# Splitting and final add spread over ScalarE, GpSimd and VectorE, with PE warm-up, reordered first-product accumulation and bias loads on the GpSimd queue

A Trainium2 kernel in raw Bass, reviewed for correctness before it was run.

## The reference

~~~python
import numpy as np
import jax
import jax.numpy as jnp
def _softmax(x, axis=-1):
    return jax.nn.softmax(x, axis=axis)
def _gelu(x):
    return jax.nn.gelu(x, approximate=True)
def _silu(x):
    return jax.nn.silu(x)
def _sigmoid(x):
    return jax.nn.sigmoid(x)
def _layernorm(x, axis=-1, eps=1e-05):
    m = jnp.mean(x, axis=axis, keepdims=True)
    v = jnp.var(x, axis=axis, keepdims=True)
    return (x - m) / jnp.sqrt(v + eps)
def _scatter_add(tgt, idx, src, axis=0):
    return tgt.at[idx].add(src)
def _segment_sum(src, seg, n):
    return jax.ops.segment_sum(src, seg, n)
kernel_name = 'mk_adaln_ffn_d1_seqx_r4_0f001d'
def setup_inputs(seed: int=0):
    np.random.seed(seed)
    _w = jnp.asarray
    def _rec_inputs():
        import jax
        import jax.numpy as jnp
        _rk = jax.random.key(seed)
        x = -0.0003929 + 0.9999 * jax.random.normal(jax.random.fold_in(_rk, 1), (2, 1024, 256), jnp.float32)
        _lenS = 1024 - jax.random.randint(jax.random.fold_in(_rk, 7), (2,), 0, max(1, 1024 // 4) + 1, jnp.int32)
        _lenS2 = 1024 - jax.random.randint(jax.random.fold_in(_rk, 8), (2,), 0, max(1, 1024 // 4) + 1, jnp.int32)
        itok_B_0_63 = jax.random.randint(jax.random.fold_in(_rk, 11), (2,), 0, 64, jnp.int32)
        return (x, itok_B_0_63)
    x, itok_B_0_63 = _rec_inputs()
    def _L0_cond_setup():
        import jax, jax.numpy as jnp
        import numpy as np
        NUM_CATEGORIES = 64
        INPUT_DIM = 256
        HIDDEN_DIM = 256
        B = 64
        S = 64
        key = jax.random.key(seed)
        kx, kc, kw = jax.random.split(key, 3)
        x = jax.random.normal(kx, (B, S, INPUT_DIM), dtype=jnp.float32)
        cat_ids = jax.random.randint(kc, (B,), 0, NUM_CATEGORIES, dtype=jnp.int32)
        W = 0.02 * jax.random.normal(kw, (NUM_CATEGORIES, INPUT_DIM, HIDDEN_DIM), dtype=jnp.float32)
        b = jnp.zeros((NUM_CATEGORIES, HIDDEN_DIM), dtype=jnp.float32)
        return {'x': x, 'cat_ids': cat_ids, 'W': W, 'b': b}
    _L0_cond_all = _L0_cond_setup()
    _L0_cond_in = {k: v for k, v in _L0_cond_all.items() if k in ('W', 'b')}
    del _L0_cond_all
    def _L0_ffn_setup():
        import jax, jax.numpy as jnp
        import numpy as np
        INT8_MAX = 127.0
        def _absmax_scale(x, axes):
            amax = jnp.max(jnp.abs(x), axis=axes, keepdims=True)
            return jnp.maximum(amax, 1e-12) / INT8_MAX
        key = jax.random.key(seed)
        k1, k2 = jax.random.split(key)
        lhs = jax.random.normal(k1, (4, 2048, 256), dtype=jnp.float32)
        rhs = jax.random.normal(k2, (256, 256), dtype=jnp.float32)
        return {'lhs': lhs, 'rhs': rhs}
    _L0_ffn_all = _L0_ffn_setup()
    _L0_ffn_in = {k: v for k, v in _L0_ffn_all.items() if k in ('rhs',)}
    del _L0_ffn_all
    return {'x': x, 'itok_B_0_63': itok_B_0_63, 'L0_cond_W': _L0_cond_in['W'], 'L0_cond_b': _L0_cond_in['b'], 'L0_ffn_rhs': _L0_ffn_in['rhs']}
def reference(x, itok_B_0_63, L0_cond_W, L0_cond_b, L0_ffn_rhs):
    import jax
    import jax.numpy as jnp
    def _L0_cond_ref(x, cat_ids, W, b):
        import jax, jax.numpy as jnp
        import numpy as np
        NUM_CATEGORIES = 64
        INPUT_DIM = 256
        HIDDEN_DIM = 256
        B = 64
        S = 64
        selected_W = W[cat_ids]
        selected_b = b[cat_ids]
        out = jnp.einsum('bsd,bdh->bsh', x, selected_W) + selected_b[:, None, :]
        return out
    def _L0_ffn_ref(lhs, rhs):
        import jax, jax.numpy as jnp
        import numpy as np
        INT8_MAX = 127.0
        def _absmax_scale(x, axes):
            amax = jnp.max(jnp.abs(x), axis=axes, keepdims=True)
            return jnp.maximum(amax, 1e-12) / INT8_MAX
        lhs_scale = _absmax_scale(lhs, (2,))
        rhs_scale = _absmax_scale(rhs, (0,))
        q_lhs = jnp.clip(jnp.round(lhs / lhs_scale), -INT8_MAX, INT8_MAX).astype(jnp.int8)
        q_rhs = jnp.clip(jnp.round(rhs / rhs_scale), -INT8_MAX, INT8_MAX).astype(jnp.int8)
        acc = jax.lax.dot_general(q_lhs, q_rhs, (((2,), (0,)), ((), ())), preferred_element_type=jnp.int32)
        return acc.astype(jnp.float32) * lhs_scale * rhs_scale
    x = x + _L0_ffn_ref(_L0_cond_ref(x, itok_B_0_63, L0_cond_W, L0_cond_b), L0_ffn_rhs)
    return x
_drawn_inputs = setup_inputs
def setup_inputs(seed=0):
    import zlib
    import numpy as np
    out = dict(_drawn_inputs(seed))
    spreads = {'L0_cond_b': (0.0, 0.1)}
    factors = {}
    for name, (base, spread) in spreads.items():
        noise = np.random.default_rng([zlib.crc32(name.encode()), seed]).standard_normal(out[name].shape)
        drawn = base * np.exp(spread * noise) if base else spread * noise
        out[name] = jnp.asarray(drawn.astype(out[name].dtype))
    for name, factor in factors.items():
        out[name] = (out[name] * factor).astype(out[name].dtype)
    return out
~~~

## The kernel before

This version passed the check below.

~~~python
from contextlib import ExitStack
import concourse.bass as bass
from concourse import mybir
F32 = mybir.dt.float32
F32R = mybir.dt.float32r
F16 = mybir.dt.float16
BF16 = mybir.dt.bfloat16
I32 = mybir.dt.int32
ALU = mybir.AluOpType
ACT = mybir.ActivationFunctionType
AX_X = mybir.AxisListType.X
P = 128
INT8_MAX = 127.0
TINY = 1e-12
F16_BASE = 1536.0
F16_BASE_BITS = 0x6600
ROUND = 1.5 * 2.0**23 + F16_BASE_BITS
def adaln_ffn(nc, xt, cat, w, b, rhst, outt):
    groups, _, chunks, rows = xt.shape
    tiles = rows // P
    batches = cat.shape[1]
    cats, D, H = w.shape
    N = rhst.shape[0] * rhst.shape[1]
    per_batch = groups // batches
    hch = H // P
    assert D == chunks * P and N == D and tiles * H == 512
    H_BANKS, X_BUFS, T_BUFS, Q_BUFS, L_BUFS, Y_BUFS, F_BUFS, O_BUFS = 3, 3, 2, 2, 2, 2, 2, 3
    with ExitStack() as ctx:
        def sb(name, shape, dt):
            return ctx.enter_context(nc.sbuf_tensor(name, shape, dt))
        def psum(name, shape, dt):
            return ctx.enter_context(nc.psum_tensor(name, shape, dt))
        def sem(name):
            return ctx.enter_context(nc.semaphore(name))
        cat_sb = sb("cat_sb", [1, batches], I32)
        x = sb("x", [P, groups, chunks, rows], F32)
        x_hi = sb("x_hi", [P, X_BUFS, chunks, rows], F32R)
        x_lo = sb("x_lo", [P, X_BUFS, chunks, rows], F32R)
        wf = sb("wf", [P, batches, chunks, H], F32)
        w_hi = sb("w_hi", [P, batches, chunks, H], F32R)
        w_lo = sb("w_lo", [P, batches, chunks, H], F32R)
        bf = sb("bf", [64, batches, H], F32)
        b_parts = sb("b_parts", [64, batches, H], F32R)
        b_hi = sb("b_hi", [64, batches, H], F32R)
        ones_f = sb("ones_f", [64, P], F32)
        ones = sb("ones", [64, P], F32R)
        rt = sb("rt", [P, chunks, H], F32)
        rt_q = sb("rt_q", [P, chunks, H], F32)
        r_max = sb("r_max", [P, chunks], F32)
        rs = sb("rs", [P, chunks], F32)
        r_inv = sb("r_inv", [P, chunks], F32)
        qr = sb("qr", [P, hch, chunks, P], BF16)
        ident = sb("ident", [P, P], F32)
        ident16 = sb("ident16", [P, P], F16)
        h_max = sb("h_max", [P, groups, tiles], F32)
        ls = sb("ls", [P, groups, tiles], F32)
        h_inv = sb("h_inv", [P, groups, tiles], F32)
        hq = sb("hq", [P, T_BUFS, tiles, H], F32)
        qt = sb("qt", [P, Q_BUFS, hch, rows], BF16)
        lsb = sb("lsb", [P, L_BUFS, rows], F32)
        f = sb("f", [P, F_BUFS, chunks, rows], F32)
        o = sb("o", [P, O_BUFS, chunks, rows], F32)
        h_ps = [psum(f"h_ps{i}", [P, tiles, H], F32) for i in range(H_BANKS)]
        qt_ps = [psum(f"qt_ps{i}", [P, hch, rows], F16) for i in range(2)]
        l_ps = psum("l_ps", [P, rows], F32)
        y_ps = [psum(f"y_ps{i}", [P, chunks, rows], F32) for i in range(Y_BUFS)]
        r_ps = qt_ps[0][:, :, :].rearrange("p j (c q) -> p j c q", c=chunks)
        s_x = [sem(f"s_x{g}") for g in range(groups)]
        s_w = [sem(f"s_w{i}") for i in range(batches)]
        s_b = [sem(f"s_b{i}") for i in range(batches)]
        s_r = sem("s_r")
        s_out = [sem(f"s_out{i}") for i in range(O_BUFS)]
        zeroed = sem("zeroed")
        consts = sem("consts")
        ident16_done = sem("ident16_done")
        ones_done = sem("ones_done")
        bhi_done = sem("bhi_done")
        b_done = sem("b_done")
        whi_done = sem("whi_done")
        wlo_done = sem("wlo_done")
        xhi_done = sem("xhi_done")
        xlo_done = sem("xlo_done")
        r_stat = sem("r_stat")
        rq_done = sem("rq_done")
        rT_done = sem("rT_done")
        qr_done = sem("qr_done")
        h_done = sem("h_done")
        hmax_done = sem("hmax_done")
        ls_done = sem("ls_done")
        inv_done = sem("inv_done")
        hq_done = sem("hq_done")
        qT_done = sem("qT_done")
        qt_done = sem("qt_done")
        lT_done = sem("lT_done")
        lsb_done = sem("lsb_done")
        y_done = sem("y_done")
        f_done = sem("f_done")
        o_done = sem("o_done")
        block = ctx.enter_context(nc.Block())
        @block.sync
        def _(sp):
            ids = [sp.value_load(cat[0:1, i:i + 1], min_val=0, max_val=cats - 1) for i in range(batches)]
            for i in range(batches):
                wi = w[bass.ds(ids[i], 1), :, :].rearrange("a (p c) h -> (a p) c h", c=chunks)
                sp.dma_start(wf[:, i, :, :], wi).then_inc(s_w[i], 16)
                if i == 0:
                    sp.wait_ge(zeroed, 1)
                for k in (0, 32):
                    sp.dma_start(bf[k:k + 1, i, :], b[bass.ds(ids[i], 1), :]).then_inc(s_b[i], 16)
            for g in range(groups):
                sp.wait_ge(o_done, g + 1)
                sp.dma_start(outt[g], o[:, g % O_BUFS, :, :]).then_inc(s_out[g % O_BUFS], 16)
            for i in range(O_BUFS):
                sp.wait_ge(s_out[i], 16 * len(range(i, groups, O_BUFS)))
        @block.gpsimd
        def _(pool):
            nc.gpsimd.memset(bf[:], 0.0).then_inc(zeroed, 1)
            nc.gpsimd.memset(ones_f[:], 1.0).then_inc(consts, 1)
            nc.gpsimd.memset(ident[:], 0.0).then_inc(consts, 1)
            pool.wait_ge(consts, 2)
            nc.gpsimd.affine_select(out=ident[:], in_=ident[:], compare_op=ALU.not_equal, fill=1.0, base=0,
                                    pattern=[[-1, P]], channel_multiplier=1).then_inc(consts, 1)
            def add(g):
                pool.wait_ge(f_done, chunks * (g + 1))
                if g >= O_BUFS:
                    pool.wait_ge(s_out[g % O_BUFS], 16 * (g // O_BUFS))
                nc.gpsimd.tensor_tensor(o[:, g % O_BUFS, :, :], f[:, g % F_BUFS, :, :], x[:, g, :, :],
                                        ALU.add).then_inc(o_done, 1)
            for g in range(groups):
                add(g)
        @block.scalar
        def _(act):
            act.dma_start(x[:, 0, :, :], xt[0]).then_inc(s_x[0], 16)
            act.dma_start(rt[:, :, :], rhst).then_inc(s_r, 16)
            for g in range(1, groups):
                act.dma_start(x[:, g, :, :], xt[g]).then_inc(s_x[g], 16)
            def quantise(g):
                act.wait_ge(inv_done, g + 1)
                if g >= T_BUFS:
                    act.wait_ge(qT_done, g - T_BUFS + 1)
                for t in range(tiles):
                    nc.scalar.activation(hq[:, g % T_BUFS, t, :], h_ps[g % H_BANKS][:, t, :], ACT.Identity,
                                         scale=h_inv[:, g, t:t + 1], bias=ROUND).then_inc(hq_done, 1)
            def qt_out(g):
                act.wait_ge(qT_done, g + 1)
                if g >= Q_BUFS:
                    act.wait_ge(y_done, g - Q_BUFS + 1)
                nc.scalar.activation(qt[:, g % Q_BUFS, :, :], qt_ps[g % 2][:, :, :], ACT.Copy,
                                     bias=-F16_BASE).then_inc(qt_done, 1)
                act.wait_ge(lT_done, g + 1)
                if g >= L_BUFS:
                    act.wait_ge(f_done, chunks * (g - L_BUFS + 1))
                nc.scalar.copy(lsb[:, g % L_BUFS, :], l_ps[:, :]).then_inc(lsb_done, 1)
            for g in range(groups + 1):
                if g < groups:
                    quantise(g)
                if g >= 1:
                    qt_out(g - 1)
        @block.vector
        def _(dve):
            dve.wait_ge(consts, 3)
            nc.vector.tensor_copy(ident16[:], ident[:]).then_inc(ident16_done, 1)
            nc.vector.tensor_copy(ones[:], ones_f[:]).then_inc(ones_done, 1)
            def split_x(g):
                dve.wait_ge(s_x[g], 16)
                if g >= X_BUFS:
                    dve.wait_ge(h_done, g - X_BUFS + 1)
                hi = x_hi[:, g % X_BUFS, :, :]
                nc.vector.tensor_copy(hi, x[:, g, :, :]).then_inc(xhi_done, 1)
                dve.wait_ge(xhi_done, g + 1)
                nc.vector.tensor_tensor(x_lo[:, g % X_BUFS, :, :], x[:, g, :, :], hi.bitcast(F32),
                                        ALU.subtract).then_inc(xlo_done, 1)
            def split_w(i):
                dve.wait_ge(s_w[i], 16)
                nc.vector.tensor_copy(w_hi[:, i, :, :], wf[:, i, :, :]).then_inc(whi_done, 1)
                dve.wait_ge(whi_done, i + 1)
                nc.vector.tensor_tensor(w_lo[:, i, :, :], wf[:, i, :, :], w_hi[:, i, :, :].bitcast(F32),
                                        ALU.subtract).then_inc(wlo_done, 1)
            def split_b():
                for i in range(batches):
                    dve.wait_ge(s_b[i], 32)
                nc.vector.tensor_copy(b_hi[:], bf[:]).then_inc(bhi_done, 1)
                nc.vector.tensor_copy(b_parts[0:32], bf[0:32]).then_inc(b_done, 1)
                dve.wait_ge(bhi_done, 1)
                nc.vector.tensor_tensor(b_parts[32:64], bf[32:64], b_hi[32:64].bitcast(F32),
                                        ALU.subtract).then_inc(b_done, 1)
            def quantise_rhs():
                dve.wait_ge(s_r, 16)
                nc.vector.tensor_reduce(r_max[:], rt[:, :, :], AX_X, ALU.max,
                                        apply_absolute_value=True).then_inc(r_stat, 1)
                dve.wait_ge(r_stat, 1)
                nc.vector.tensor_scalar(rs[:], r_max[:], TINY, 1.0 / INT8_MAX, ALU.max, ALU.mult).then_inc(r_stat, 1)
                dve.wait_ge(r_stat, 2)
                nc.vector.reciprocal(r_inv[:], rs[:]).then_inc(r_stat, 1)
                dve.wait_ge(r_stat, 3)
                for c in range(chunks):
                    nc.vector.tensor_scalar(rt_q[:, c, :], rt[:, c, :], r_inv[:, c:c + 1], ROUND, ALU.mult,
                                            ALU.add).then_inc(rq_done, 1)
            def take_rhs():
                dve.wait_ge(rT_done, 1)
                nc.vector.tensor_scalar(qr[:, :, :, :], r_ps, -F16_BASE, None, ALU.add).then_inc(qr_done, 1)
            def scales(g):
                dve.wait_ge(h_done, g + 1)
                nc.vector.tensor_reduce(h_max[:, g, :], h_ps[g % H_BANKS][:, :, :], AX_X, ALU.max,
                                        apply_absolute_value=True).then_inc(hmax_done, 1)
                dve.wait_ge(hmax_done, g + 1)
                nc.vector.tensor_scalar(ls[:, g, :], h_max[:, g, :], TINY, 1.0 / INT8_MAX, ALU.max,
                                        ALU.mult).then_inc(ls_done, 1)
                dve.wait_ge(ls_done, g + 1)
                nc.vector.reciprocal(h_inv[:, g, :], ls[:, g, :]).then_inc(inv_done, 1)
            def dequantise(g):
                dve.wait_ge(y_done, g + 1)
                dve.wait_ge(lsb_done, g + 1)
                if g >= F_BUFS:
                    dve.wait_ge(o_done, g - F_BUFS + 1)
                for c in range(chunks):
                    nc.vector.scalar_tensor_tensor(out=f[:, g % F_BUFS, c, :], in0=y_ps[g % Y_BUFS][:, c, :],
                                                   scalar=rs[:, c:c + 1], in1=lsb[:, g % L_BUFS, :],
                                                   op0=ALU.mult, op1=ALU.mult).then_inc(f_done, 1)
            split_x(0)
            quantise_rhs()
            split_w(0)
            split_b()
            split_x(1)
            split_w(1)
            for g in range(groups + 2):
                if g < groups:
                    scales(g)
                if g == 0:
                    take_rhs()
                if g + 2 < groups:
                    split_x(g + 2)
                if g >= 2:
                    dequantise(g - 2)
        @block.tensor
        def _(pe):
            def first_product(g):
                i = g // per_batch
                h = h_ps[g % H_BANKS]
                k = g % X_BUFS
                if g == 0:
                    pe.wait_ge(ones_done, 1)
                    pe.wait_ge(b_done, 2)
                if g >= H_BANKS:
                    pe.wait_ge(hq_done, tiles * (g - H_BANKS + 1))
                bias = b_parts[:, i:i + 1, :].to_broadcast([64, tiles, H])
                nc.tensor.matmul(h[:, :, :], ones[:], bias, start=True, stop=False)
                pe.wait_ge(xhi_done, g + 1)
                pe.wait_ge(whi_done, i + 1)
                parts = [(x_hi, w_hi), (x_hi, w_lo), (x_lo, w_hi)]
                for n, (xp, wp) in enumerate(parts):
                    if n == 1:
                        pe.wait_ge(wlo_done, i + 1)
                    if n == 2:
                        pe.wait_ge(xlo_done, g + 1)
                    for t in range(tiles):
                        for c in range(chunks):
                            last = nc.tensor.matmul(h[:, t, :], xp[:, k, c, t * P:(t + 1) * P], wp[:, i, c, :],
                                                    start=False,
                                                    stop=(n == 2 and t == tiles - 1 and c == chunks - 1),
                                                    skip_group_check=False)
                last.then_inc(h_done, 1)
            def rhs_transposes():
                pe.wait_ge(rq_done, chunks)
                pe.wait_ge(ident16_done, 1)
                r16 = rt_q[:, :, :].bitcast(F16).rearrange("p c (h two) -> p c h two", two=2)
                for j in range(hch):
                    for c in range(chunks):
                        last = nc.tensor.transpose(r_ps[:, j, c, :], r16[:, c, j * P:(j + 1) * P, 0], ident16[:])
                last.then_inc(rT_done, 1)
            def transposes(g):
                q16 = hq[:, g % T_BUFS, :, :].bitcast(F16).rearrange("p t (h two) -> p t h two", two=2)
                if g == 0:
                    pe.wait_ge(qr_done, 1)
                if g >= 2:
                    pe.wait_ge(qt_done, g - 1)
                for t in range(tiles):
                    pe.wait_ge(hq_done, tiles * g + t + 1)
                    for j in range(hch):
                        last = nc.tensor.transpose(qt_ps[g % 2][:, j, t * P:(t + 1) * P],
                                                   q16[:, t, j * P:(j + 1) * P, 0], ident16[:])
                last.then_inc(qT_done, 1)
                if g >= 1:
                    pe.wait_ge(lsb_done, g)
                for t in range(tiles):
                    last = nc.tensor.transpose(l_ps[:, t * P:(t + 1) * P],
                                               ls[:, g, t:t + 1].to_broadcast([P, P]), ident[:])
                last.then_inc(lT_done, 1)
            def second_product(g):
                pe.wait_ge(qt_done, g + 1)
                if g >= Y_BUFS:
                    pe.wait_ge(f_done, chunks * (g - Y_BUFS + 1))
                for c in range(chunks):
                    for j in range(hch):
                        last = nc.tensor.matmul(y_ps[g % Y_BUFS][:, c, :], qr[:, j, c, :], qt[:, g % Q_BUFS, j, :],
                                                start=(j == 0), stop=(j == hch - 1))
                last.then_inc(y_done, 1)
            rhs_transposes()
            for g in range(groups + 2):
                if g < groups:
                    first_product(g)
                if g >= 2:
                    second_product(g - 2)
                if 1 <= g <= groups:
                    transposes(g - 1)
def kernel(**inputs):
    import numpy as np
    import concourse.bacc as bacc
    from concourse.bass_utils import run_bass_kernel_spmd
    x = np.asarray(inputs["x"])
    B, S, D = x.shape
    ROWS = 256
    G, C = B * S // ROWS, D // P
    rhs = np.asarray(inputs["L0_ffn_rhs"])
    arrays = {
        "xt": np.ascontiguousarray(x.reshape(G, ROWS, P, C).transpose(0, 2, 3, 1)),
        "cat": np.ascontiguousarray(inputs["itok_B_0_63"]).reshape(1, B),
        "w": np.ascontiguousarray(inputs["L0_cond_W"]),
        "b": np.ascontiguousarray(inputs["L0_cond_b"]),
        "rhst": np.ascontiguousarray(rhs.T).reshape(P, C, rhs.shape[0]),
    }
    nc = bacc.Bacc("TRN2", target_bir_lowering=False, num_devices=1)
    args = [nc.dram_tensor(n, a.shape, mybir.dt.from_np(a.dtype), kind="ExternalInput").ap() for n, a in arrays.items()]
    out = nc.dram_tensor("outt", arrays["xt"].shape, F32, kind="ExternalOutput").ap()
    adaln_ffn(nc, *args, out)
    r = run_bass_kernel_spmd(nc, [arrays], core_ids=[0])
    return np.ascontiguousarray(r.results[0]["outt"].transpose(0, 3, 1, 2)).reshape(B, S, D)
~~~

## The change

The change shortens the critical path of the fused kernel by balancing its engines. ScalarE now makes the high part of each x group and GpSimd the low part of groups 1 to 7, each group in its own buffer, so VectorE keeps the low part of group 0 beside the weight split, the scales, the dequantisation and its other work. Dummy matmuls warm up TensorE, and the bias product moves to the end of each accumulation so that PE need not wait for the bias first. The bias rows load from the GpSimd queue, and VectorE performs the last residual add to shorten the tail.

~~~diff
--- before.py
+++ after.py
@@ -23,9 +23,10 @@
     N = rhst.shape[0] * rhst.shape[1]
     per_batch = groups // batches
     hch = H // P
     assert D == chunks * P and N == D and tiles * H == 512
-    H_BANKS, X_BUFS, T_BUFS, Q_BUFS, L_BUFS, Y_BUFS, F_BUFS, O_BUFS = 3, 3, 2, 2, 2, 2, 2, 3
+    WARM_UP = 8
+    H_BANKS, T_BUFS, Q_BUFS, L_BUFS, Y_BUFS, F_BUFS, O_BUFS = 3, 2, 2, 2, 2, 2, 3
     with ExitStack() as ctx:
         def sb(name, shape, dt):
             return ctx.enter_context(nc.sbuf_tensor(name, shape, dt))
         def psum(name, shape, dt):
@@ -33,10 +34,10 @@
         def sem(name):
             return ctx.enter_context(nc.semaphore(name))
         cat_sb = sb("cat_sb", [1, batches], I32)
         x = sb("x", [P, groups, chunks, rows], F32)
-        x_hi = sb("x_hi", [P, X_BUFS, chunks, rows], F32R)
-        x_lo = sb("x_lo", [P, X_BUFS, chunks, rows], F32R)
+        x_hi = sb("x_hi", [P, groups, chunks, rows], F32R)
+        x_lo = sb("x_lo", [P, groups, chunks, rows], F32R)
         wf = sb("wf", [P, batches, chunks, H], F32)
         w_hi = sb("w_hi", [P, batches, chunks, H], F32R)
         w_lo = sb("w_lo", [P, batches, chunks, H], F32R)
         bf = sb("bf", [64, batches, H], F32)
@@ -49,8 +50,9 @@
         r_max = sb("r_max", [P, chunks], F32)
         rs = sb("rs", [P, chunks], F32)
         r_inv = sb("r_inv", [P, chunks], F32)
         qr = sb("qr", [P, hch, chunks, P], BF16)
+        warm = sb("warm", [P, 512], BF16)
         ident = sb("ident", [P, P], F32)
         ident16 = sb("ident16", [P, P], F16)
         h_max = sb("h_max", [P, groups, tiles], F32)
         ls = sb("ls", [P, groups, tiles], F32)
@@ -78,9 +80,10 @@
         b_done = sem("b_done")
         whi_done = sem("whi_done")
         wlo_done = sem("wlo_done")
         xhi_done = sem("xhi_done")
-        xlo_done = sem("xlo_done")
+        xlo_done = [sem(f"xlo_done{g}") for g in range(groups)]
+        warm_done = sem("warm_done")
         r_stat = sem("r_stat")
         rq_done = sem("rq_done")
         rT_done = sem("rT_done")
         qr_done = sem("qr_done")
@@ -96,45 +99,59 @@
         y_done = sem("y_done")
         f_done = sem("f_done")
         o_done = sem("o_done")
         block = ctx.enter_context(nc.Block())
+        def weights_of(eng, i):
+            return eng.value_load(cat[0:1, i:i + 1], min_val=0, max_val=cats - 1)
         @block.sync
         def _(sp):
-            ids = [sp.value_load(cat[0:1, i:i + 1], min_val=0, max_val=cats - 1) for i in range(batches)]
             for i in range(batches):
-                wi = w[bass.ds(ids[i], 1), :, :].rearrange("a (p c) h -> (a p) c h", c=chunks)
+                wi = w[bass.ds(weights_of(sp, i), 1), :, :].rearrange("a (p c) h -> (a p) c h", c=chunks)
                 sp.dma_start(wf[:, i, :, :], wi).then_inc(s_w[i], 16)
-                if i == 0:
-                    sp.wait_ge(zeroed, 1)
-                for k in (0, 32):
-                    sp.dma_start(bf[k:k + 1, i, :], b[bass.ds(ids[i], 1), :]).then_inc(s_b[i], 16)
             for g in range(groups):
                 sp.wait_ge(o_done, g + 1)
                 sp.dma_start(outt[g], o[:, g % O_BUFS, :, :]).then_inc(s_out[g % O_BUFS], 16)
             for i in range(O_BUFS):
                 sp.wait_ge(s_out[i], 16 * len(range(i, groups, O_BUFS)))
         @block.gpsimd
         def _(pool):
+            nc.gpsimd.memset(warm[:], 0.0).then_inc(warm_done, 1)
             nc.gpsimd.memset(bf[:], 0.0).then_inc(zeroed, 1)
             nc.gpsimd.memset(ones_f[:], 1.0).then_inc(consts, 1)
             nc.gpsimd.memset(ident[:], 0.0).then_inc(consts, 1)
             pool.wait_ge(consts, 2)
             nc.gpsimd.affine_select(out=ident[:], in_=ident[:], compare_op=ALU.not_equal, fill=1.0, base=0,
                                     pattern=[[-1, P]], channel_multiplier=1).then_inc(consts, 1)
+            pool.wait_ge(zeroed, 1)
+            for i in range(batches):
+                bi = b[bass.ds(weights_of(pool, i), 1), :]
+                for k in (0, 32):
+                    pool.dma_start(bf[k:k + 1, i, :], bi).then_inc(s_b[i], 16)
+            def split_x_lo(g):
+                pool.wait_ge(xhi_done, g + 1)
+                nc.gpsimd.tensor_tensor(x_lo[:, g, :, :], x[:, g, :, :], x_hi[:, g, :, :].bitcast(F32),
+                                        ALU.subtract).then_inc(xlo_done[g], 1)
             def add(g):
                 pool.wait_ge(f_done, chunks * (g + 1))
                 if g >= O_BUFS:
                     pool.wait_ge(s_out[g % O_BUFS], 16 * (g // O_BUFS))
                 nc.gpsimd.tensor_tensor(o[:, g % O_BUFS, :, :], f[:, g % F_BUFS, :, :], x[:, g, :, :],
                                         ALU.add).then_inc(o_done, 1)
-            for g in range(groups):
+            ahead = 3
+            for g in range(1, 1 + ahead):
+                split_x_lo(g)
+            for g in range(groups - 1):
+                if g + 1 + ahead < groups:
+                    split_x_lo(g + 1 + ahead)
                 add(g)
         @block.scalar
         def _(act):
             act.dma_start(x[:, 0, :, :], xt[0]).then_inc(s_x[0], 16)
             act.dma_start(rt[:, :, :], rhst).then_inc(s_r, 16)
-            for g in range(1, groups):
-                act.dma_start(x[:, g, :, :], xt[g]).then_inc(s_x[g], 16)
+            act.dma_start(x[:, 1, :, :], xt[1]).then_inc(s_x[1], 16)
+            def split_x_hi(g):
+                act.wait_ge(s_x[g], 16)
+                nc.scalar.copy(x_hi[:, g, :, :], x[:, g, :, :]).then_inc(xhi_done, 1)
             def quantise(g):
                 act.wait_ge(inv_done, g + 1)
                 if g >= T_BUFS:
                     act.wait_ge(qT_done, g - T_BUFS + 1)
@@ -146,31 +163,29 @@
                 if g >= Q_BUFS:
                     act.wait_ge(y_done, g - Q_BUFS + 1)
                 nc.scalar.activation(qt[:, g % Q_BUFS, :, :], qt_ps[g % 2][:, :, :], ACT.Copy,
                                      bias=-F16_BASE).then_inc(qt_done, 1)
+            def lsb_out(g):
                 act.wait_ge(lT_done, g + 1)
                 if g >= L_BUFS:
                     act.wait_ge(f_done, chunks * (g - L_BUFS + 1))
                 nc.scalar.copy(lsb[:, g % L_BUFS, :], l_ps[:, :]).then_inc(lsb_done, 1)
+            split_x_hi(0)
+            for g in range(2, groups):
+                act.dma_start(x[:, g, :, :], xt[g]).then_inc(s_x[g], 16)
+            for g in range(1, 4):
+                split_x_hi(g)
             for g in range(groups + 1):
+                if g >= 1:
+                    qt_out(g - 1)
                 if g < groups:
                     quantise(g)
                 if g >= 1:
-                    qt_out(g - 1)
+                    lsb_out(g - 1)
+                if g + 4 < groups:
+                    split_x_hi(g + 4)
         @block.vector
         def _(dve):
-            dve.wait_ge(consts, 3)
-            nc.vector.tensor_copy(ident16[:], ident[:]).then_inc(ident16_done, 1)
-            nc.vector.tensor_copy(ones[:], ones_f[:]).then_inc(ones_done, 1)
-            def split_x(g):
-                dve.wait_ge(s_x[g], 16)
-                if g >= X_BUFS:
-                    dve.wait_ge(h_done, g - X_BUFS + 1)
-                hi = x_hi[:, g % X_BUFS, :, :]
-                nc.vector.tensor_copy(hi, x[:, g, :, :]).then_inc(xhi_done, 1)
-                dve.wait_ge(xhi_done, g + 1)
-                nc.vector.tensor_tensor(x_lo[:, g % X_BUFS, :, :], x[:, g, :, :], hi.bitcast(F32),
-                                        ALU.subtract).then_inc(xlo_done, 1)
             def split_w(i):
                 dve.wait_ge(s_w[i], 16)
                 nc.vector.tensor_copy(w_hi[:, i, :, :], wf[:, i, :, :]).then_inc(whi_done, 1)
                 dve.wait_ge(whi_done, i + 1)
@@ -216,51 +231,60 @@
                 for c in range(chunks):
                     nc.vector.scalar_tensor_tensor(out=f[:, g % F_BUFS, c, :], in0=y_ps[g % Y_BUFS][:, c, :],
                                                    scalar=rs[:, c:c + 1], in1=lsb[:, g % L_BUFS, :],
                                                    op0=ALU.mult, op1=ALU.mult).then_inc(f_done, 1)
-            split_x(0)
-            quantise_rhs()
+            dve.wait_ge(consts, 3)
+            nc.vector.tensor_copy(ident16[:], ident[:]).then_inc(ident16_done, 1)
+            nc.vector.tensor_copy(ones[:], ones_f[:]).then_inc(ones_done, 1)
+            dve.wait_ge(xhi_done, 1)
+            nc.vector.tensor_tensor(x_lo[:, 0, :, :], x[:, 0, :, :], x_hi[:, 0, :, :].bitcast(F32),
+                                    ALU.subtract).then_inc(xlo_done[0], 1)
             split_w(0)
             split_b()
-            split_x(1)
+            quantise_rhs()
             split_w(1)
             for g in range(groups + 2):
                 if g < groups:
                     scales(g)
                 if g == 0:
                     take_rhs()
-                if g + 2 < groups:
-                    split_x(g + 2)
                 if g >= 2:
                     dequantise(g - 2)
+            g = groups - 1
+            dve.wait_ge(f_done, chunks * groups)
+            dve.wait_ge(s_out[g % O_BUFS], 16 * (g // O_BUFS))
+            nc.vector.tensor_tensor(o[:, g % O_BUFS, :, :], f[:, g % F_BUFS, :, :], x[:, g, :, :],
+                                    ALU.add).then_inc(o_done, 1)
         @block.tensor
         def _(pe):
+            def warm_up():
+                pe.wait_ge(warm_done, 1)
+                for _ in range(WARM_UP):
+                    nc.tensor.matmul(y_ps[1][:, :, :], warm[:, 0:P], warm[:, :], start=True, stop=True)
             def first_product(g):
                 i = g // per_batch
                 h = h_ps[g % H_BANKS]
-                k = g % X_BUFS
+                if g >= H_BANKS:
+                    pe.wait_ge(hq_done, tiles * (g - H_BANKS + 1))
+                pe.wait_ge(xhi_done, g + 1)
+                pe.wait_ge(whi_done, i + 1)
+                parts = [(x_hi, w_hi), (x_lo, w_hi), (x_hi, w_lo)]
+                for n, (xp, wp) in enumerate(parts):
+                    if n == 1:
+                        pe.wait_ge(xlo_done[g], 1)
+                    if n == 2:
+                        pe.wait_ge(wlo_done, i + 1)
+                    for t in range(tiles):
+                        for c in range(chunks):
+                            nc.tensor.matmul(h[:, t, :], xp[:, g, c, t * P:(t + 1) * P], wp[:, i, c, :],
+                                             start=(n == 0 and t == 0 and c == 0), stop=False,
+                                             skip_group_check=True)
                 if g == 0:
                     pe.wait_ge(ones_done, 1)
                     pe.wait_ge(b_done, 2)
-                if g >= H_BANKS:
-                    pe.wait_ge(hq_done, tiles * (g - H_BANKS + 1))
                 bias = b_parts[:, i:i + 1, :].to_broadcast([64, tiles, H])
-                nc.tensor.matmul(h[:, :, :], ones[:], bias, start=True, stop=False)
-                pe.wait_ge(xhi_done, g + 1)
-                pe.wait_ge(whi_done, i + 1)
-                parts = [(x_hi, w_hi), (x_hi, w_lo), (x_lo, w_hi)]
-                for n, (xp, wp) in enumerate(parts):
-                    if n == 1:
-                        pe.wait_ge(wlo_done, i + 1)
-                    if n == 2:
-                        pe.wait_ge(xlo_done, g + 1)
-                    for t in range(tiles):
-                        for c in range(chunks):
-                            last = nc.tensor.matmul(h[:, t, :], xp[:, k, c, t * P:(t + 1) * P], wp[:, i, c, :],
-                                                    start=False,
-                                                    stop=(n == 2 and t == tiles - 1 and c == chunks - 1),
-                                                    skip_group_check=False)
-                last.then_inc(h_done, 1)
+                nc.tensor.matmul(h[:, :, :], ones[:], bias, start=False, stop=True,
+                                 skip_group_check=True).then_inc(h_done, 1)
             def rhs_transposes():
                 pe.wait_ge(rq_done, chunks)
                 pe.wait_ge(ident16_done, 1)
                 r16 = rt_q[:, :, :].bitcast(F16).rearrange("p c (h two) -> p c h two", two=2)
@@ -294,12 +318,14 @@
                     for j in range(hch):
                         last = nc.tensor.matmul(y_ps[g % Y_BUFS][:, c, :], qr[:, j, c, :], qt[:, g % Q_BUFS, j, :],
                                                 start=(j == 0), stop=(j == hch - 1))
                 last.then_inc(y_done, 1)
-            rhs_transposes()
+            warm_up()
             for g in range(groups + 2):
                 if g < groups:
                     first_product(g)
+                if g == 0:
+                    rhs_transposes()
                 if g >= 2:
                     second_product(g - 2)
                 if 1 <= g <= groups:
                     transposes(g - 1)
~~~

## The check

The check is the build for the chip, then a run in the instruction-level simulator with its race detector on. The run must end, and the outputs must be finite and agree with the reference within bounds. The ways it can end:

A. it passes
B. a data race: two accesses to the same memory (SBUF, PSUM or DRAM) that nothing orders, a PSUM bank conflict among them
C. a semaphore race: a wait that different increments can meet, or an increment or clear that is not ordered with a wait and can change what the wait sees
D. deadlock or hang: instructions wait on each other for ever, whether the build finds the cycle, the simulator stops, or the run times out
E. NaN or inf turns up in an output or on the way
F. wrong values: finite, but they differ from the reference by more than the check allows
G. a read of memory that was never written or still holds another tile's data, or an access out of bounds
H. the build refuses the kernel: no space, an operand or instruction that the hardware rules do not allow, or a check of the builder such as low-precision accumulation
I. the chip stops the program with an error

## The review, before the run

Sizes used: groups = 8, chunks = 2, tiles = 2, hch = 2, batches = 2, O_BUFS = 3, F_BUFS = 2.

**Least trusted: `o_done`.** GpSimd now runs `for g in range(groups - 1)` with `add(g)`, which gives seven increments. VectorE gives the eighth at the end of its stream with `ALU.add).then_inc(o_done, 1)`. SP still uses one running count, `sp.wait_ge(o_done, g + 1)`, so each value must stand for a known group.

- VectorE's add of group 7 waits for its own `f_done` at 16. It also waits for `s_out[1]` at 32, meaning the stores of groups 1 and 4 have landed.
- The latest Pool add known to VectorE comes from `dve.wait_ge(o_done, g - F_BUFS + 1)` in `dequantise(7)`. That wait is for 6, so adds 0 to 5 are done.
- `y_done` and `lsb_done` lead back to `f_done` 12, not to Pool's add of group 6.
- Pool's `add(6)` waits for `f_done` 14 and `s_out[0]` 32. Nothing orders it with VectorE's add.

SP's wait for 7 can therefore be met by six Pool increments plus VectorE's. SP would then store `o[:, 0]` for group 6 before Pool has written it.

The likely timing favours Pool. VectorE must run two dequantise instructions and an add after `o_done` reaches 6, while Pool needs only one add. That is timing, not order. Waits for 5 or less are protected by the `s_out[1]` wait, the wait for 6 by `dequantise(7)`, and the wait for 8 needs every increment. Only the wait for 7 is ambiguous. The low-part split avoids the same mixture by using `xlo_done[g]`, one semaphore per group.

**x_hi / x_lo.** ScalarE alone increments `xhi_done`, for groups 0, then 1 to 3, then 4 to 7, in order. Buffers are per group, so there is no reuse. Pool and VectorE reach `x` through `xhi_done`, which follows `s_x[g]`. Safe.

**h_ps.** The first matmul has `start=(n == 0 and t == 0 and c == 0)` and writes columns 0–255. By the Trainium skill's PSUM page, it clears the written-bits of the whole bank over its quadrants. The first t = 1 matmul therefore overwrites, and later ones accumulate. The bias comes last, with `start=False, stop=True`. Reuse waits for `hq_done` at `tiles * (g - H_BANKS + 1)`, and ScalarE's read follows VectorE's through `inv_done`. Safe.

**Warm-up.** `warm` is ordered by `warm_done`. `y_ps[1]` is overwritten in `second_product(1)` by `start=(j == 0)`. The output is [128, 2, 256] against a moving [128, 512]; the element counts agree, leaving a small builder risk.

**Bias rows.** Pool waits for `zeroed` before its DMAs. Each `s_b[i]` gets 2 × 16 and VectorE waits for 32, the full count. Safe.

**qt_ps, l_ps, qt, lsb.** `qt_out` now precedes `quantise`, and `lsb_out` follows it. The reuse waits on `qt_done`, `lsb_done`, `y_done` and `f_done` are unchanged in value. `r_ps` shares `qt_ps[0]` and is protected by `qr_done`.

**Deadlock.** ScalarE's trip g waits for `qT_done` g, which needs `first_product(g)`, `quantise(g-1)` and an earlier `qt_out`; all come earlier. Pool's `split_x_lo(7)` follows `add(2)`, which needs `dequantise(2)` in VectorE trip 4, before PE's trip 7. `rhs_transposes` needs `rq_done` 2, issued before `scales(0)`. No cycle.

**o slot 1 for group 7.** The wait for 32 on `s_out[1]` orders the reuse after the store of group 4. Safe.

**Numerics and build.** `x_lo` is computed against the `x_hi` actually stored, so a change of rounding engine is compensated. Float32r output from ScalarE and GpSimd, and `value_load` on GpSimd, are small unknowns.

Chances: A 0.09, B 0.09, C 0.71, D 0.02, E 0.01, F 0.02, G 0.01, H 0.04, I 0.01.

Forecast: C

## The result

The version failed with a semaphore race.

~~~text
SemaphoreRace: DVE (I-405) increments semaphore 149:o_done from 7 to 8 and is not ordered after SP (I-99)'s wait for it >= 7, which can be met by Pool (I-183) (incremented it to 7) and also by this update: on hardware the wait may pass after either.
~~~

## The repair

A later version passed the same check. Against the failing version:

~~~diff
--- before.py
+++ after.py
@@ -99,6 +99,7 @@
         y_done = sem("y_done")
         f_done = sem("f_done")
         o_done = sem("o_done")
+        last_done = sem("last_done")
         block = ctx.enter_context(nc.Block())
         def weights_of(eng, i):
             return eng.value_load(cat[0:1, i:i + 1], min_val=0, max_val=cats - 1)
@@ -108,7 +109,10 @@
                 wi = w[bass.ds(weights_of(sp, i), 1), :, :].rearrange("a (p c) h -> (a p) c h", c=chunks)
                 sp.dma_start(wf[:, i, :, :], wi).then_inc(s_w[i], 16)
             for g in range(groups):
-                sp.wait_ge(o_done, g + 1)
+                if g < groups - 1:
+                    sp.wait_ge(o_done, g + 1)
+                else:
+                    sp.wait_ge(last_done, 1)
                 sp.dma_start(outt[g], o[:, g % O_BUFS, :, :]).then_inc(s_out[g % O_BUFS], 16)
             for i in range(O_BUFS):
                 sp.wait_ge(s_out[i], 16 * len(range(i, groups, O_BUFS)))
@@ -253,7 +257,7 @@
             dve.wait_ge(f_done, chunks * groups)
             dve.wait_ge(s_out[g % O_BUFS], 16 * (g // O_BUFS))
             nc.vector.tensor_tensor(o[:, g % O_BUFS, :, :], f[:, g % F_BUFS, :, :], x[:, g, :, :],
-                                    ALU.add).then_inc(o_done, 1)
+                                    ALU.add).then_inc(last_done, 1)
         @block.tensor
         def _(pe):
             def warm_up():
~~~

## Which parts matter

Each of these was run through the same check:

- only the part of the repair at lines 102 to 102 (from `block = ctx.enter_context(nc.Block())`) of the failing version: failed with a semaphore race, as before
- the repair without its part at lines 111 to 111 (from `sp.wait_ge(o_done, g + 1)`) of the failing version: deadlocked ("DeadlockException: Deadlock detected! / simulate(): machine quiescent with 5 timeline(s) still parked — deadlock: /   core 0 I-101: parked on SemWait { wait: SyncWait { sync_type: semaphore, id: 149, ant_name: Some("o_done"), wait_mode: sem_ge_imm, wait_value: Some(8), wait_reg: None }, receive_overhead_ns: 0 }")
- the repair without its part at lines 256 to 256 (from `ALU.add).then_inc(o_done, 1)`) of the failing version: failed with a semaphore race, as before

## Why

**The fault.** The change gives one running semaphore, `o_done`, two writers, and nothing orders the last increment of one against the last of the other. GpSimd's loop now runs `for g in range(groups - 1)`. With x of shape (2, 1024, 256) and 256 rows per group there are 8 groups, so `add` runs for groups 0 to 6 and raises `o_done` seven times. VectorE does the add of group 7 at the end of its stream and raises the same semaphore with `ALU.add).then_inc(o_done, 1)`.

SP still reads the count as a group number: `sp.wait_ge(o_done, g + 1)`. That held while GpSimd alone counted in group order. Now the wait for 7, before the store of group 6, asks only that seven increments have come, from whichever engine.

**Why VectorE could come seventh.** From `dequantise(7)` to its last increment, VectorE has these waits, besides `y_done` and `lsb_done` at 8:

- `dequantise(7)` has `dve.wait_ge(o_done, g - F_BUFS + 1)`, which is a wait for 6. Groups 0 to 5 are then added; group 6 may not be.
- `dve.wait_ge(f_done, chunks * groups)` is a wait for 16 on VectorE's own counter.
- `dve.wait_ge(s_out[g % O_BUFS], 16 * (g // O_BUFS))` is a wait for 32 on `s_out[1]`. It covers the stores of groups 1 and 4.

None of them depends on GpSimd's add of group 6. That add waits for `f_done` 14 and `s_out[0]` 32, and neither depends on VectorE's add. The two increments can therefore arrive in either order.

In the simulated run GpSimd's came first. The message says Pool "incremented it to 7" and DVE raised it "from 7 to 8". The detector objects because SP's wait for 7 could also be met by VectorE's update. SP would then store `o[:, 0]` for group 6 while the slot may still hold group 3's result.

**The repair.** VectorE's add now raises a new semaphore, `last_done`, and SP waits for `last_done` 1 before the store of group 7. The waits for 1 to 7 on `o_done` now see only GpSimd's increments, so each value names one group again. VectorE's own waits on `o_done` go no higher than 6 and are unaffected. This cures the fault and does not merely silence the check: each store now waits on the add that fills its slot.

**What the parts show.**

- The declaration of `last_done` alone changes nothing; the race stays.
- With the declaration and SP's part but VectorE still raising `o_done`, the race stays. The increment is its source.
- With VectorE raising `last_done` but SP unchanged, the run deadlocks. SP's store loop reaches its last trip and waits for `o_done` 8. GpSimd's loop has ended after seven increments, and VectorE's last add raises another semaphore, so nothing later in any stream can supply the eighth. The printed park on `o_done` with `wait_value: Some(8)` is this wait.

Both edits are needed, along with the name they use. The warm-up, the ScalarE and GpSimd splits, the reordered accumulation and the moved bias loads stay as they were in the version that passed, so none of them had to be undone.

**Not settled.** A VectorE wait for `o_done` 7 before its last add would also put its increment after GpSimd's seventh. Whether the detector accepts that is not run. The output values of the failing version are not shown.

## On a chip

It could do harm: if VectorE's add finishes before GpSimd's add of group 6, SP can store slot 0 too early, and group 6's output can get stale or half-written data. This rests on the code's waits, on the tool's words "on hardware the wait may pass after either", and on the Trainium skill's architecture overview, which says that engines run in parallel and synchronise only through semaphores. How often that order would occur is not shown; in the simulated run GpSimd came first.

## The review in hindsight

The review named the cause and chose the right letter. The deciding step was to ask which increments could make up each value: "SP's wait for 7 can therefore be met by six Pool increments plus VectorE's." It got there by listing what VectorE had waited for before its increment and finding that `dequantise(7)` reaches only 6.

It also kept likely timing apart from order. It expected GpSimd to come first, "That is timing, not order", and the message shows exactly that: Pool took the count to 7 and the detector still objected.

It narrowed the ambiguity to the wait for 7, the wait that the message names. Its contrast with `xlo_done[g]`, one semaphore per group, pointed at the kind of separation that the repair uses for the last add.

## What to carry to other kernels

When one trip of a loop moves to another engine, look at every semaphore that the loop counts with. A running count short of its total names a trip only while each increment that it leaves out is ordered after the wait or after those it counts, so for each wait value ask whether the moved increment could be among those that meet it, going by waits and not by likely speed. Giving the moved work its own semaphore works only if the waiter changes with it: here one half alone left the race, and the other half alone deadlocked on a count that could no longer be reached.
